# Rebalancing the PSUM evacuation and mask work across engines, and routing the softmax reciprocals through a compact DRAM buffer before broadcasting them

A Trainium2 kernel in raw Bass, reviewed for correctness before it was run.

## The reference

~~~python
import numpy as np
import jax
import jax.numpy as jnp
def _softmax(x, axis=-1):
    return jax.nn.softmax(x, axis=axis)
def _gelu(x):
    return jax.nn.gelu(x, approximate=True)
def _silu(x):
    return jax.nn.silu(x)
def _sigmoid(x):
    return jax.nn.sigmoid(x)
def _layernorm(x, axis=-1, eps=1e-05):
    m = jnp.mean(x, axis=axis, keepdims=True)
    v = jnp.var(x, axis=axis, keepdims=True)
    return (x - m) / jnp.sqrt(v + eps)
def _scatter_add(tgt, idx, src, axis=0):
    return tgt.at[idx].add(src)
def _segment_sum(src, seg, n):
    return jax.ops.segment_sum(src, seg, n)
kernel_name = 'mk_cond_seq_d2_seqx_r4_04f29e'
def setup_inputs(seed: int=0):
    np.random.seed(seed)
    _w = jnp.asarray
    def _rec_inputs():
        import jax
        import jax.numpy as jnp
        _rk = jax.random.key(seed)
        x = -0.0002928 + 1 * jax.random.normal(jax.random.fold_in(_rk, 1), (8, 512, 256), jnp.float32)
        _lenS = 512 - jax.random.randint(jax.random.fold_in(_rk, 7), (8,), 0, max(1, 512 // 4) + 1, jnp.int32)
        _lenS2 = 512 - jax.random.randint(jax.random.fold_in(_rk, 8), (8,), 0, max(1, 512 // 4) + 1, jnp.int32)
        itok_B_0_7 = jax.random.randint(jax.random.fold_in(_rk, 11), (8,), 0, 8, jnp.int32)
        itok_B_34_63 = jax.random.randint(jax.random.fold_in(_rk, 13), (8,), 34, 64, jnp.int32)
        fside_Bx16xSxS_0 = -1.47943e-05 + 1.00017 * jax.random.normal(jax.random.fold_in(_rk, 14), (8, 16, 512, 512), jnp.float32)
        _validS = jnp.arange(512)[None, :] < _lenS[:, None]
        _validS2 = jnp.arange(512)[None, :] < _lenS2[:, None]
        _causal = jnp.tril(jnp.ones((512, 512), dtype=bool))
        mask_Bx1xSxS_bk0 = jnp.logical_not(jnp.broadcast_to(_validS[:, None, None, :], (8, 1, 512, 512)))
        return (x, itok_B_0_7, itok_B_34_63, fside_Bx16xSxS_0, mask_Bx1xSxS_bk0)
    x, itok_B_0_7, itok_B_34_63, fside_Bx16xSxS_0, mask_Bx1xSxS_bk0 = _rec_inputs()
    def _L0_cond_setup():
        import jax, jax.numpy as jnp
        import numpy as np
        E, H, I = (8, 256, 1024)
        B, S = (4, 256)
        LN_EPS = 1e-12
        key = jax.random.key(seed)
        ks = jax.random.split(key, 8)
        x = jax.random.normal(ks[0], (B, S, H), dtype=jnp.float32)
        expert_idx = jax.random.randint(ks[1], (B,), 0, E, dtype=jnp.int64)
        Wi = jax.random.normal(ks[2], (E, H, I), dtype=jnp.float32) * 0.02
        bi = jnp.zeros((E, I), dtype=jnp.float32)
        Wo = jax.random.normal(ks[3], (E, I, H), dtype=jnp.float32) * 0.02
        bo = jnp.zeros((E, H), dtype=jnp.float32)
        gamma = jnp.ones((E, H), dtype=jnp.float32)
        beta = jnp.zeros((E, H), dtype=jnp.float32)
        return {'input_tensor': x, 'expert_idx': expert_idx, 'Wi': Wi, 'bi': bi, 'Wo': Wo, 'bo': bo, 'gamma': gamma, 'beta': beta}
    _L0_cond_all = _L0_cond_setup()
    _L0_cond_in = {k: v for k, v in _L0_cond_all.items() if k in ('Wi', 'bi', 'Wo', 'bo', 'gamma', 'beta')}
    del _L0_cond_all
    def _L1_cond_setup():
        import jax, jax.numpy as jnp
        import numpy as np
        import math
        D_MODEL = 256
        N_HEAD = 16
        HEAD_DIM = D_MODEL // N_HEAD
        D_FF = 1024
        NUM_STEPS = 100.0
        RESCALE = 4000.0
        EPS = 1e-05
        def _sin_emb(t):
            half = D_MODEL // 2
            x = t.astype(jnp.float32) / NUM_STEPS * RESCALE
            freqs = jnp.exp(jnp.arange(half, dtype=jnp.float32) * (-math.log(10000.0) / (half - 1)))
            e = x[:, None] * freqs[None, :]
            return jnp.concatenate([jnp.sin(e), jnp.cos(e)], axis=-1)
        def _ln(x):
            m = jnp.mean(x, axis=-1, keepdims=True)
            v = jnp.var(x, axis=-1, keepdims=True)
            return (x - m) / jnp.sqrt(v + EPS)
        def _gelu2(x):
            return x * jax.nn.sigmoid(1.702 * x)
        key = jax.random.key(seed)
        ks = jax.random.split(key, 24)
        B, S, D, F = (4, 128, D_MODEL, D_FF)
        std = 0.02
        inp = {'src': jax.random.normal(ks[0], (B, S, D), dtype=jnp.float32), 'src_mask': jax.random.randint(ks[1], (B, 1, S, S), 0, 2).astype(bool), 'timestep': jax.random.randint(ks[2], (B,), 0, 100, dtype=jnp.int32), 'attention_bias': jax.random.normal(ks[3], (B, N_HEAD, S, S), dtype=jnp.float32), 'W_ada': jax.random.normal(ks[4], (D, 2 * D), dtype=jnp.float32) * std, 'b_ada': jnp.zeros((2 * D,), dtype=jnp.float32), 'Wq': jax.random.normal(ks[5], (D, D), dtype=jnp.float32) * std, 'bq': jnp.zeros((D,), dtype=jnp.float32), 'Wk': jax.random.normal(ks[6], (D, D), dtype=jnp.float32) * std, 'bk': jnp.zeros((D,), dtype=jnp.float32), 'Wv': jax.random.normal(ks[7], (D, D), dtype=jnp.float32) * std, 'bv': jnp.zeros((D,), dtype=jnp.float32), 'Wo': jax.random.normal(ks[8], (D, D), dtype=jnp.float32) * std, 'bo': jnp.zeros((D,), dtype=jnp.float32), 'W1': jax.random.normal(ks[9], (D, F), dtype=jnp.float32) * std, 'b1': jnp.zeros((F,), dtype=jnp.float32), 'W2': jax.random.normal(ks[10], (F, D), dtype=jnp.float32) * std, 'b2': jnp.zeros((D,), dtype=jnp.float32), 'g2': jnp.ones((D,), dtype=jnp.float32), 'beta2': jnp.zeros((D,), dtype=jnp.float32)}
        return inp
    _L1_cond_all = _L1_cond_setup()
    _L1_cond_in = {k: v for k, v in _L1_cond_all.items() if k in ('W_ada', 'b_ada', 'Wq', 'bq', 'Wk', 'bk', 'Wv', 'bv', 'Wo', 'bo', 'W1', 'b1', 'W2', 'b2', 'g2', 'beta2')}
    del _L1_cond_all
    return {'x': x, 'itok_B_0_7': itok_B_0_7, 'itok_B_34_63': itok_B_34_63, 'fside_Bx16xSxS_0': fside_Bx16xSxS_0, 'mask_Bx1xSxS_bk0': mask_Bx1xSxS_bk0, 'L0_cond_Wi': _L0_cond_in['Wi'], 'L0_cond_bi': _L0_cond_in['bi'], 'L0_cond_Wo': _L0_cond_in['Wo'], 'L0_cond_bo': _L0_cond_in['bo'], 'L0_cond_gamma': _L0_cond_in['gamma'], 'L0_cond_beta': _L0_cond_in['beta'], 'L1_cond_W_ada': _L1_cond_in['W_ada'], 'L1_cond_b_ada': _L1_cond_in['b_ada'], 'L1_cond_Wq': _L1_cond_in['Wq'], 'L1_cond_bq': _L1_cond_in['bq'], 'L1_cond_Wk': _L1_cond_in['Wk'], 'L1_cond_bk': _L1_cond_in['bk'], 'L1_cond_Wv': _L1_cond_in['Wv'], 'L1_cond_bv': _L1_cond_in['bv'], 'L1_cond_Wo': _L1_cond_in['Wo'], 'L1_cond_bo': _L1_cond_in['bo'], 'L1_cond_W1': _L1_cond_in['W1'], 'L1_cond_b1': _L1_cond_in['b1'], 'L1_cond_W2': _L1_cond_in['W2'], 'L1_cond_b2': _L1_cond_in['b2'], 'L1_cond_g2': _L1_cond_in['g2'], 'L1_cond_beta2': _L1_cond_in['beta2']}
def reference(x, itok_B_0_7, itok_B_34_63, fside_Bx16xSxS_0, mask_Bx1xSxS_bk0, L0_cond_Wi, L0_cond_bi, L0_cond_Wo, L0_cond_bo, L0_cond_gamma, L0_cond_beta, L1_cond_W_ada, L1_cond_b_ada, L1_cond_Wq, L1_cond_bq, L1_cond_Wk, L1_cond_bk, L1_cond_Wv, L1_cond_bv, L1_cond_Wo, L1_cond_bo, L1_cond_W1, L1_cond_b1, L1_cond_W2, L1_cond_b2, L1_cond_g2, L1_cond_beta2):
    import jax
    import jax.numpy as jnp
    def _L0_cond_ref(input_tensor, expert_idx, Wi, bi, Wo, bo, gamma, beta):
        import jax, jax.numpy as jnp
        import numpy as np
        E, H, I = (8, 256, 1024)
        B, S = (4, 256)
        LN_EPS = 1e-12
        Wi_b = Wi[expert_idx]
        bi_b = bi[expert_idx]
        Wo_b = Wo[expert_idx]
        bo_b = bo[expert_idx]
        g_b = gamma[expert_idx]
        be_b = beta[expert_idx]
        h = jax.nn.gelu(jnp.einsum('bsh,bhi->bsi', input_tensor, Wi_b) + bi_b[:, None, :], approximate=False)
        o = jnp.einsum('bsi,bih->bsh', h, Wo_b) + bo_b[:, None, :]
        r = o + input_tensor
        mu = jnp.mean(r, axis=-1, keepdims=True)
        var = jnp.mean(jnp.square(r - mu), axis=-1, keepdims=True)
        y = (r - mu) * jax.lax.rsqrt(var + LN_EPS)
        return y * g_b[:, None, :] + be_b[:, None, :]
    def _L1_cond_ref(src, src_mask, timestep, attention_bias, W_ada, b_ada, Wq, bq, Wk, bk, Wv, bv, Wo, bo, W1, b1, W2, b2, g2, beta2):
        import jax, jax.numpy as jnp
        import numpy as np
        import math
        D_MODEL = 256
        N_HEAD = 16
        HEAD_DIM = D_MODEL // N_HEAD
        D_FF = 1024
        NUM_STEPS = 100.0
        RESCALE = 4000.0
        EPS = 1e-05
        def _sin_emb(t):
            half = D_MODEL // 2
            x = t.astype(jnp.float32) / NUM_STEPS * RESCALE
            freqs = jnp.exp(jnp.arange(half, dtype=jnp.float32) * (-math.log(10000.0) / (half - 1)))
            e = x[:, None] * freqs[None, :]
            return jnp.concatenate([jnp.sin(e), jnp.cos(e)], axis=-1)
        def _ln(x):
            m = jnp.mean(x, axis=-1, keepdims=True)
            v = jnp.var(x, axis=-1, keepdims=True)
            return (x - m) / jnp.sqrt(v + EPS)
        def _gelu2(x):
            return x * jax.nn.sigmoid(1.702 * x)
        B, S, D = src.shape
        emb = jax.nn.silu(_sin_emb(timestep)) @ W_ada + b_ada
        scale, shift = jnp.split(emb[:, None, :], 2, axis=-1)
        x = _ln(src) * (1.0 + scale) + shift
        q = (x @ Wq + bq).reshape(B, S, N_HEAD, HEAD_DIM).transpose(0, 2, 1, 3)
        k = (x @ Wk + bk).reshape(B, S, N_HEAD, HEAD_DIM).transpose(0, 2, 1, 3)
        v = (x @ Wv + bv).reshape(B, S, N_HEAD, HEAD_DIM).transpose(0, 2, 1, 3)
        scores = jnp.einsum('bhqd,bhkd->bhqk', q / math.sqrt(HEAD_DIM), k)
        scores = scores + attention_bias
        scores = jnp.where(src_mask, -jnp.inf, scores.astype(jnp.float32))
        probs = jax.nn.softmax(scores, axis=-1).astype(v.dtype)
        ctx = jnp.einsum('bhqk,bhkd->bhqd', probs, v)
        ctx = ctx.transpose(0, 2, 1, 3).reshape(B, S, D)
        x = x + (ctx @ Wo + bo)
        h = _ln(x) * g2 + beta2
        ff = _gelu2(h @ W1 + b1) @ W2 + b2
        return x + ff
    x = _L0_cond_ref(x, itok_B_0_7, L0_cond_Wi, L0_cond_bi, L0_cond_Wo, L0_cond_bo, L0_cond_gamma, L0_cond_beta)
    x = _L1_cond_ref(x, mask_Bx1xSxS_bk0, itok_B_34_63, fside_Bx16xSxS_0, L1_cond_W_ada, L1_cond_b_ada, L1_cond_Wq, L1_cond_bq, L1_cond_Wk, L1_cond_bk, L1_cond_Wv, L1_cond_bv, L1_cond_Wo, L1_cond_bo, L1_cond_W1, L1_cond_b1, L1_cond_W2, L1_cond_b2, L1_cond_g2, L1_cond_beta2)
    return x
_drawn_inputs = setup_inputs
def setup_inputs(seed=0):
    import zlib
    import numpy as np
    out = dict(_drawn_inputs(seed))
    spreads = {'L0_cond_bi': (0.0, 0.1),
     'L0_cond_bo': (0.0, 0.1),
     'L0_cond_gamma': (1.0, 0.2),
     'L0_cond_beta': (0.0, 0.1),
     'L1_cond_b_ada': (0.0, 0.1),
     'L1_cond_bq': (0.0, 0.8),
     'L1_cond_bk': (0.0, 0.8),
     'L1_cond_bv': (0.0, 0.267),
     'L1_cond_bo': (0.0, 0.1),
     'L1_cond_b1': (0.0, 0.1),
     'L1_cond_b2': (0.0, 0.1),
     'L1_cond_g2': (1.0, 0.6),
     'L1_cond_beta2': (0.0, 0.676)}
    factors = {'fside_Bx16xSxS_0': 8.0, 'L1_cond_Wq': 8.0, 'L1_cond_Wk': 8.0}
    for name, (base, spread) in spreads.items():
        noise = np.random.default_rng([zlib.crc32(name.encode()), seed]).standard_normal(out[name].shape)
        drawn = base * np.exp(spread * noise) if base else spread * noise
        out[name] = jnp.asarray(drawn.astype(out[name].dtype))
    for name, factor in factors.items():
        out[name] = (out[name] * factor).astype(out[name].dtype)
    return out
~~~

## The kernel before

This version passed the check below.

Parts that the change does not touch are left out, as marked.

~~~python
from contextlib import ExitStack
import concourse.bass as bass
from concourse import mybir
F32 = mybir.dt.float32
F32R = mybir.dt.float32r
BF16 = mybir.dt.bfloat16
I32 = mybir.dt.int32
U8 = mybir.dt.uint8
ALU = mybir.AluOpType
ACT = mybir.ActivationFunctionType
AX = mybir.AxisListType
B, S, D, I, H, HD = 8, 512, 256, 1024, 16, 16
NT = S // 128
NK = D // 128
NM = I // 128
VW = HD + 1
PT = 16 * 6
NEG = -1.0e30
BIG = 3.0e38
TERMS = [(0, 0), (0, 1), (0, 2), (1, 0), (1, 1), (1, 2), (2, 0), (2, 1)]
NP3 = len(TERMS)
KR = HD * NP3
UNITS = B * H
N = UNITS * NT
NB, NP, NS, EARLY, MORE = 5, 8, 3, 5, 21
NH = 4
LAG, XLAG, PSTEP, CLAG, SLAG, FIRST = 4, 1, 4, 2, 12, 20
ON_ACT = (0, 2, 4)
ALONE, BY_PE = 25, 6
FIRST_TILES = 3
EARLY_C = 486
QK_STEP, ROWS_AT = 6, (184, 248, 312, 376, 440)
NR = 32
MIX = [1, 1, 1, 1, 1, 2, 2, 1, 1, 1, 1, 1, 1, 1, 0]
SIDE_A, SIDE_END, SIDE_C = (1, 3), (0, 1, 1, 1, 2, 2, 2, 2), (1, 2, 3)
PI = 3.1415925
class Port:
    def __init__(self, e):
        self.e, self.passed = e, {}
    def wait_ge(self, sem, n):
        if n > self.passed.get(sem.name, 0):
            self.e.wait_ge(sem, n)
            self.passed[sem.name] = n
def rows(a):
    return a.rearrange("(t p) d -> p t d", p=128)
def kpn(a):
    return a.rearrange("(k p) n -> p k n", p=128)
def bc(a, n):
    return a.unsqueeze(1).broadcast_to([128, n, D])
def advance(steps, n):
    for _ in range(n):
        if next(steps, "end") == "end":
            return
def drain(steps):
    for _ in steps:
        pass
def turned_bank(n):
    return n % 3 if n < MORE else (n - MORE - 1) % 4
def turned_depth(n):
    return 3 if n < MORE else 4
def evac_on_act(n):
    return n < ALONE or n % 5 in ON_ACT
def evacs(n):
    full, rest = divmod(max(n + 1 - ALONE, 0), 5)
    a = min(n + 1, ALONE) + full * len(ON_ACT) + sum(i < rest for i in ON_ACT)
    return a, n + 1 - a
def on_pool(u):
    return u >= BY_PE and u % 4 != 3
def masks(u, half):
    return 2 * sum(on_pool(i) for i in range(u)) + half + 1
def program(nc, x, x_t, itok, tstep, bias, mask, Wi, bi, Wo0, bo0, gam, bet, Wada, bada, Wq, bq, Wk, bk, Wv, bv,
            Wo, bo, W1, b1, W2, b2, g2, be2, ident, freqs, out):
    with ExitStack() as ctx:
        def sem(name):
            return ctx.enter_context(nc.semaphore(name))
        def dram(name, shape, dt):
            return nc.dram_tensor(name, shape, dt, kind="Internal").ap()
        def sbuf(stack, name, shape, dt=F32):
            return stack.enter_context(nc.sbuf_tensor(f"t_{name}", shape, dt))
        def psum(stack, name, shape):
            return stack.enter_context(nc.psum_tensor(name, shape, F32))
        sc_qk = dram("sc_qk", [B, 2, NK, NP3, 128, S], BF16)
        sc_v = dram("sc_v", [B, 128, NT, H * VW], F32)
        sc_x2 = dram("sc_x2", [B, 128, NT, D], F32)
        sc_ss = dram("sc_ss", [B, 2 * D], F32)
        sc_c = dram("sc_c", [B, NK, HD, H // NK, S], F32)
        sc_d, sc_r = dram("sc_d", [B, H, S], F32), dram("sc_r", [B, NK, HD, H // NK, S], F32)
        d_id, d_it, d_c, d_w, d_xt, d_wi, d_wo, d_v, d_ss, d_ssb = (sem(f"d_{n}") for n in ("id", "it", "c", "w", "xt", "wi", "wo", "v", "ss", "ssb"))
        d_wi0 = [sem(f"d_wi0{i}") for i in range(4)]
        d_x, d_s, d_bi, d_x2 = ([sem(f"d_{n}{i}") for i in range(2)] for n in ("x", "s", "bi", "x2"))
        d_p = [[sem(f"d_p{p}{n}") for n in range(2)] for p in range(2)]
        d_b = [sem(f"d_b{i}") for i in range(NB)]
        d_q, d_m, d_vb, d_cs = ([sem(f"d_{n}{i}") for i in range(2)] for n in ("q", "m", "vb", "cs"))
        d_cw, d_rb, d_dn, d_rs = (sem(f"d_{n}") for n in ("cw", "rb", "dn", "rs"))
        d_l, d_r, d_out = ([sem(f"d_{n}{i}") for i in range(2)] for n in ("l", "r", "out"))
        p_hid, p_down, p_x2T, p_q, p_v, p_emb = (sem(f"p_{n}") for n in ("hid", "down", "x2T", "q", "v", "emb"))
        a_gelu, a_hTh, a_xTh, a_wih, a_woh, a_x2Th, a_p0, a_p1, a_wsm, a_sin = (
            sem(f"a_{n}") for n in ("gelu", "hTh", "xTh", "wih", "woh", "x2Th", "p0", "p1", "wsm", "sin"))
        v_idb, v_hTl, v_woh, v_wi0, v_wo0, v_xT0, v_x2Tl, v_r1, v_y1, v_x2, v_qr, v_v, v_wsm, v_bq, v_one, v_ang, v_exr, v_emo, v_ch = (
            sem(f"v_{n}") for n in ("idb", "hTl", "woh", "wi0", "wo0", "xT0", "x2Tl", "r1", "y1", "x2", "qr", "v", "wsm", "bq", "one", "ang", "exr", "emo", "ch"))
        v_var1, v_var2, v_var3, g_pw, g_rs1, g_rs2, g_rs3 = (sem(n) for n in ("v_var1", "v_var2", "v_var3", "g_pw", "g_rs1", "g_rs2", "g_rs3"))
        g_wil, g_wol, g_xTl, g_xb, g_p2 = (sem(f"g_{n}") for n in ("wil", "wol", "xTl", "xb", "p2"))
        p_sc, p_T, p_pv = (sem(f"p_{n}") for n in ("sc", "T", "pv"))
        a_exp, a_ev, a_cv, a_mb, a_cw = (sem(f"a_{n}") for n in ("exp", "ev", "cv", "mb", "cw"))
        v_max, v_ev, v_vz, v_rc = (sem(f"v_{n}") for n in ("max", "ev", "vz", "rc"))
        g_M, g_cw, g_na = (sem(f"g_{n}") for n in ("M", "cw", "na"))
        p_prj, p_lT, p_up, p_dn = (sem(f"p_{n}") for n in ("prj", "lT", "up", "dn"))
        a_cTh, a_lTh, a_gel2, a_fTh = (sem(f"a_{n}") for n in ("cTh", "lTh", "gel2", "fTh"))
        v_lTl, v_x3, v_hl, v_fTl, v_os = (sem(f"v_{n}") for n in ("lTl", "x3", "hl", "fTl", "os"))
        g_xbo, g_x3b, g_cm, g_cTl = (sem(f"g_{n}") for n in ("xbo", "x3b", "cm", "cTl"))
        base = ctx.enter_context(ExitStack())
        idf = sbuf(base, "idf", [128, 128])
        idb = sbuf(base, "idb", [128, 128], BF16)
        half = sbuf(base, "half", [128, NT])
        na = sbuf(base, "na", [128, B, NT])
        with ExitStack() as st:
            psH = [psum(st, f"psH{i}", [128, 512]) for i in range(NH)]
            psO = psum(st, "psO", [128, NT, D])
            psQ = [psum(st, f"psQ{i}", [128, 512]) for i in range(2)]
            wi_f, wo_f = sbuf(st, "wi_f", [128, NK, I]), sbuf(st, "wo_f", [128, NM, D])
            wi_s = [sbuf(st, f"wi{n}", [128, NK, I], F32R) for n in "hl"]
            xt = sbuf(st, "xt", [128, NK, S])
            xT = [sbuf(st, f"xT{n}", [128, NK, S], F32R) for n in "hl"]
            wo_s = [sbuf(st, f"wo{n}", [128, NM, D], F32R) for n in "hl"]
            hT = [sbuf(st, f"hT{n}", [128, NM, S], F32R) for n in "hl"]
            xs = [sbuf(st, f"x{i}", [128, NT, D]) for i in range(2)]
            itk = sbuf(st, "itk", [1, B], I32)
            tsb = sbuf(st, "tsb", [128, B], I32)
            frq = sbuf(st, "frq", [128, 1])
            em = sbuf(st, "em", [128, 8, 2 * B])
# ... lines 131 to 135 left out
            wsm = {n: [sbuf(st, f"w{n}{p}", [128, NK, D], F32R) for p in "hl"] for n in "qkv"}
            stt, mv, rs = sbuf(st, "stt", [128, NT, 6]), [sbuf(st, f"mv{i}", [128, NT, 2]) for i in range(2)], [sbuf(st, f"rs{i}", [128, NT]) for i in range(2)]
            bqk = sbuf(st, "bqk", [128, 2, NK])
            bvb = sbuf(st, "bvb", [128, D])
# ... lines 140 to 146 left out
        with ExitStack() as st:
# ... lines 148 to 163 left out
            cv = [sbuf(st, f"cv{i}", [128, 512]) for i in range(2)]
            dn, rr = (sbuf(st, n, [128, H * S // 128]) for n in ("dn", "rr"))
            ws = {"o": (Wo, NK, D), "1": (W1, NK, I), "2": (W2, NM, D)}
            wl = {n: [sbuf(st, f"cw{n}{p}", [128, k, w], F32R) for p in "hl"] for n, (_, k, w) in ws.items()}
            rb, b1c = sbuf(st, "rb", [128, 4, D]), sbuf(st, "b1c", [128, NM])
            wf = sbuf(st, "wf", [128, 512])
        with ExitStack() as st:
# ... lines 171 to 192 left out
        def qk_bank(b, n, mt):
            return psH[mt] if n and b < B - 2 else psQ[mt]
        w_chunks, load_w_at, split_w_at, at = {}, {}, {}, 104
        for w, (_, k, wd) in ws.items():
            w_chunks[w] = len(split_w_at)
            for c in range(k * wd // 512):
                load_w_at[at] = split_w_at[at + 14] = (w, c)
                at += 32
        late_stores = range(28, 28 + 12 * 12, 12)
        def sync_program(e):
            P = Port(e)
# ... lines 204 to 209 left out
            def ix(b):
                return bass.ds(expert[b], 1)
            def load_bi(b):
                load(d_bi[b % 2], bis[b % 2][:, :], bi[ix(b), :, :].rearrange("e p m -> (e p) m"))
            def load_small(b):
                for n, a in enumerate((bo0, gam, bet)):
                    load(d_s[b % 2], ob[b % 2][:, n, :], a[ix(b), :].broadcast_to([128, D]))
            def load_x(b):
                load(d_x[b % 2], xs[b % 2][:, :, :], rows(x[b]))
# ... lines 219 to 247 left out
            def store_part(b, n, a, mt):
# ... lines 249 to 252 left out
                else:
                    P.wait_ge(g_p2, 2 * b + n + 1)
                g = slice(a, NP3, 3) if n else slice(3 * a, min(3 * a + 3, NP3))
                k = len(range(NP3)[g])
                load(d_p[b % 2][n], sc_qk[b, n, mt, g].rearrange("i p s -> p i s"), parts[b % 2][n][:, a:a + 1, mt, :].broadcast_to([128, k, S]))
            def store_parts(b, a):
                for i in range(4):
# ... lines 260 to 278 left out
            load(d_w, wad[:, :, :], kpn(Wada))
            load(d_w, bad, bada.rearrange("(a n) -> a n", a=1).broadcast_to([B, 2 * D]))
            load(d_w, bqk[:, 0, :], bq)
            load(d_w, bqk[:, 1, :], bk)
            load(d_w, bvb[:, :], bv.rearrange("(a n) -> a n", a=1).broadcast_to([128, D]))
            load(d_w, wstage["q"][:, 0:NK, :], kpn(Wq))
            load(d_w, wstage["k"][:, 0:NK, :], kpn(Wk))
# ... lines 286 to 298 left out
            P.wait_ge(d_ss, 16)
            load(d_ssb, ss[:, :, :], sc_ss.unsqueeze(0).broadcast_to([128, B, 2 * D]))
            def load_bias(u):
                if u >= NB:
                    P.wait_ge(p_T, 4 * (u - NB) + 4)
                load(d_b[u % NB], bt[u % NB][:, :, :], bias[u // H, u % H])
            def load_qk(n, i):
                b, half = divmod(n, 2)
                hs = slice(2 * i, 2 * i + 2)
                P.wait_ge(p_sc, 32 * (n - 1))
                if b < 2 or n < 4:
                    for w in range(2):
                        P.wait_ge(d_p[b % 2][w], PT * (b // 2 + 1))
                for dst, w in ((qs, 0), (ks, 1)):
                    load(d_q[n % 2], dst[n % 2][:, hs, :], sc_qk[b, w, half].rearrange("i (d h) s -> (i d) h s", d=HD)[:, hs, :])
            def load_mask(b):
                P.wait_ge(a_mb, NT * b)
# ... lines 316 to 350 left out
            def attention_loads(n):
                nonlocal nextb
                while nextb < min(UNITS, n // NT + NB) and n >= 4 * (nextb - NB) + 3 + LAG + 1:
                    load_bias(nextb)
                    nextb += 1
# ... lines 356 to 365 left out
                if n in load_w_at:
# ... lines 367 to 369 left out
                    if wd > 512:
                        load(d_cw, wf[:, :], kpn(a)[:, c * 512 // wd, c * 512 % wd:c * 512 % wd + 512])
                    else:
                        load(d_cw, wf[:, :].rearrange("p (k n) -> p k n", n=wd), kpn(a)[:, c * 512 // wd:(c + 1) * 512 // wd, :])
                if n == 236:
                    for w in range(2):
                        P.wait_ge(d_p[1][w], PT * B // 2)
                if n in ROWS_AT:
                    i = ROWS_AT.index(n)
                    if i < 4:
                        load(d_rb, rb[:, i, :], (bo, g2, be2, b2)[i].rearrange("(a n) -> a n", a=1).broadcast_to([128, D]))
                    else:
                        load(d_rb, b1c[:, :], b1)
                m = n % 32 - (4 if n > 32 else FIRST)
                step = QK_STEP if n > 32 else 1
                if n < N and 0 <= m < 4 * step and m % step == 0 and n // 32 + 1 < 2 * B:
                    if n == FIRST:
                        first_stage_over()
                    load_qk(n // 32 + 1, m // step)
                if n < N and n % 64 == (22 if n < 64 else 12) and n // 64 + 1 < B:
                    load_mask(n // 64 + 1)
                if n < N and n % 64 == 28 and n // 64 + 1 < B:
                    load_v(n // 64 + 1)
                if n == EARLY_C:
                    P.wait_ge(p_sc, N - 32)
                    P.wait_ge(p_pv, UNITS // 4 - 4)
                    P.wait_ge(g_M, masks(16 * (B - 1) - 2, 1))
                    load_ctx(0)
                if n == N - 14:
                    load_x2(0)
                    load_ctx(1)
                    load_x2(1)
                m = n - LAG - CLAG - 3 * PSTEP
                if 0 <= m - 4 < N and (m - 4) % 16 == 15:
                    store_ctx((m - 4) // 16)
                if 0 <= m - 16 < N - 64 and (m - 16) % 64 == 63:
                    load_den((m - 16) // 64)
                if 0 <= m - 30 < N - 64 and (m - 30) % 64 == 63:
                    store_rec((m - 30) // 64)
            def store_ctx(gi):
                b, hg = divmod(gi, 4)
                P.wait_ge(a_cv, gi + 1)
                load(d_cs[gi % 2], sc_d[b, 4 * hg:4 * hg + 4, :], cv[gi % 2][HD:128:32, :])
                for g in range(4):
                    load(d_cs[gi % 2], sc_c[b, hg // 2, :, 4 * (hg % 2) + g, :], cv[gi % 2][32 * g:32 * g + HD, :])
            def load_den(b):
                for p in range(2):
                    P.wait_ge(d_cs[p], 80 * 2 * (b + 1))
                P.wait_ge(v_rc, b)
                load(d_dn, dn[:, :], sc_d[b].rearrange("h (c q) -> (h c) q", c=8))
            def store_rec(b):
                P.wait_ge(v_rc, b + 1)
                for k in range(NK):
                    load(d_rs, sc_r[b, k].rearrange("d h (c q) -> (h c) d q", c=8), rr[64 * k:64 * k + 64, :].unsqueeze(1).broadcast_to([64, HD, H * S // 128]))
            def load_ctx(b):
                P.wait_ge(g_cTl, b - 1)
                load(d_l[b % 2], ccs[b % 2][:, :, :], sc_c[b].rearrange("k d h s -> (d h) k s"))
                P.wait_ge(d_rs, 32 * (b + 1))
                load(d_l[b % 2], crr[b % 2][:, :, :], sc_r[b].rearrange("k d h s -> (d h) k s"))
            def load_x2(b):
                load(d_r[b % 2], cxs[b % 2][:, :, :], sc_x2[b])
            P.wait_ge(p_down, NT * B)
            for u in range(2, NB):
                load_bias(u)
            nextb, at = NB, 0
            while at < FIRST_TILES:
                attention_loads(at)
                at += 1
            steps = iter(MIX)
            for step in range(15):
                if step == 5:
                    store_parts(B - 2, 0)
                if step == 7:
                    store_v(B - 2)
                    store_parts(B - 2, 1)
                if step == 9:
                    store_x2(B - 1)
                if step == 11:
                    store_parts(B - 2, 2)
                if step == 14:
                    store_v(B - 1)
                for _ in range(MIX[step]):
                    attention_loads(at)
                    at += 1
            while at <= N + LAG - 1:
                attention_loads(at)
                at += 1
            load_ctx(2)
            P.wait_ge(v_x3, 1)
            load_x2(2)
            load_ctx(3)
            while at < N + 40:
                attention_loads(at)
                at += 1
            for b in range(B):
                if b:
                    P.wait_ge(v_os, b)
                    load(d_out[(b - 1) % 2], rows(out[b - 1]), os_[(b - 1) % 2][:, :, :])
                if b == 1:
                    load_den(B - 1)
                if b == 3:
                    store_rec(B - 1)
                if b + 3 < B:
                    P.wait_ge(v_x3, b + 2)
                    load_x2(b + 3)
                if b + 4 < B:
                    load_ctx(b + 4)
            for i in range(2):
                hs = slice(2 * i, 2 * i + 2)
                P.wait_ge(v_os, B + i)
                load(d_out[(B - 1) % 2], rows(out[B - 1])[:, hs, :], os_[(B - 1) % 2][:, hs, :])
            P.wait_ge(d_out[0], 16 * B // 2)
            P.wait_ge(d_out[1], 16 * (B // 2 + 1))
        def tensor_program(e):
            P = Port(e)
            def mm3(dst, pairs, signal, each=()):
                last = 3 * len(pairs) - 1
                for i, (lh, rh) in enumerate(pairs):
                    for w in each[i:i + 1]:
                        P.wait_ge(*w)
                    for j, (a, c) in enumerate(((0, 0), (0, 1), (1, 0))):
                        n = 3 * i + j
                        ins = e.matmul(dst, lh[a], rh[c], start=n == 0, stop=n == last)
                ins.then_inc(signal, 1)
            def hidden(b, m):
                ms = slice(m * 128, (m + 1) * 128)
                if b == 0:
                    P.wait_ge(v_wi0, m // 4 + 1)
                    P.wait_ge(g_wil, m // 4 + (m // 2) % 2)
                    P.wait_ge(v_xT0, 1)
                else:
                    P.wait_ge(g_wil, b + 2)
                    P.wait_ge(g_xTl, b)
                P.wait_ge(v_hTl, 8 * b + m - NH + 1)
                if m < NK and b > 2:
                    P.wait_ge(v_qr, 4 * (b - 3) + NK + m + 1)
                mm3(psH[m % NH][:, :], [([w[:, kk, ms] for w in wi_s], [z[:, kk, :] for z in xT]) for kk in range(NK)], p_hid)
            def down(b, t):
# ... lines 508 to 525 left out
            def qkv(b):
                for n, w in enumerate("qk"):
                    for mt in range(NK):
                        ms = slice(mt * 128, (mt + 1) * 128)
                        P.wait_ge(v_wsm, n + 1)
                        P.wait_ge(v_x2Tl, NK * (b + 1))
                        if n and b < B - 2:
                            P.wait_ge(v_hTl, 8 * (b + 2) + NH + mt + 1)
                        elif n:
# ... lines 535 to 551 left out
            def first_stage():
                for i in range(B):
                    for m in range(NM):
                        hidden(i, m)
                        if m == 3 and i >= 2:
                            turn_x2(i - 2)
                    if i >= 2:
                        drain(qkv(i - 2))
                    for t in range(NT):
                        if i == B - 1 and t == NT - 1:
                            turn_x2(B - 2)
                        down(i, t)
# ... lines 564 to 574 left out
            def scores(n):
                u, t = divmod(n, NT)
                b, h = divmod(u, H)
                g = u // 8
                s = psS[n % NS][:, :]
                P.wait_ge(v_max, n - NS + 1)
                if not on_pool(u):
                    P.wait_ge(a_mb, NT * (b + 1))
                    P.wait_ge(v_idb, 1)
# ... lines 584 to 586 left out
            def turn_p(n):
                u, t = divmod(n, NT)
                P.wait_ge(v_r1, B)
                P.wait_ge(a_exp, n + 1)
# ... lines 591 to 610 left out
            def attention(n):
# ... lines 612 to 619 left out
                for kk in range(NT):
                    m = n - LAG - CLAG - PSTEP * kk
                    if 0 <= m < N and m % 16 == 15:
                        context(m // 16, kk)
            def turn_l(b):
# ... lines 625 to 689 left out
        def scalar_program(e):
            P = Port(e)
# ... lines 692 to 756 left out
            def first_stage():
                split_xt(0)
                split_wi(0)
                for i in range(B):
                    for m in range(NM):
                        hidden(i, m)
                        if m == 3 and i >= 2:
                            turn_x2(i - 2)
                        if m == 3 and i == 0:
                            split_wo0()
                    steps = qkv(i - 2) if i >= 2 else iter(())
                    for n in range(7):
                        advance(steps, 1)
                        if n == 3 and i + 1 < B:
                            split_xt(i + 1)
                            split_wi(i + 1)
# ... lines 773 to 807 left out
            def split_w(w, c):
                cs = slice(c * 512, (c + 1) * 512)
                P.wait_ge(d_cw, 16 * (w_chunks[w] + c + 1))
                copy(wl[w][0].rearrange("p k n -> p (k n)")[:, cs], wf[:, :], a_cw)
            def attention(n):
                if n in split_w_at:
                    split_w(*split_w_at[n])
                if n < N and n // 64 + 1 < B and n % 4 == 1 and 33 <= n % 64 < 49:
                    read_mask(n // 64 + 1, n % 64 // 4 - 8)
                if 0 <= n - LAG < N and evac_on_act(n - LAG):
                    evac(n - LAG)
                if 0 <= n - XLAG < N:
                    exps(n - XLAG)
                m = n - LAG - CLAG - PSTEP * (NT - 1)
                if 0 <= m < N and m % 16 == 15:
                    context_out(m // 16)
            def high_c(b):
# ... lines 825 to 836 left out
            def up(b, m):
                f = chf[m % 3]
                k = 8 * b + m
                P.wait_ge(p_up, k + 1)
                P.wait_ge(d_rb, 80)
                P.wait_ge(v_fTl, k // 8 * 8 + m - 2 if m >= 3 else (k - 2 if b else 0))
                e.activation(f[:, :], psH2[m % 2][:, :], ACT.Gelu_apprx_sigmoid, bias=b1c[:, m:m + 1]).then_inc(a_gel2, 1)
# ... lines 844 to 846 left out
            e.dma_start(idf[:, :], ident).then_inc(d_id, 16)
            e.dma_start(tsb[:, :], tstep.rearrange("(a b) -> a b", a=1).broadcast_to([128, B])).then_inc(d_c, 16)
            e.dma_start(frq[:, :], freqs).then_inc(d_c, 16)
            P.wait_ge(g_pw, 1)
# ... lines 851 to 870 left out
            high_c(1)
            P.wait_ge(d_rb, 80)
            e.activation(warm[:, :], b1c[:, :], ACT.Gelu_apprx_sigmoid)
            while at < N + 40:
# ... lines 875 to 877 left out
            for b in range(B):
                for m in range(NM):
                    up(b, m)
                    if m == 3 and b + 2 < B:
                        high_c(b + 2)
                if b + 1 < B:
                    turn_l(b + 1)
        def vector_program(e):
            P = Port(e)
            chained = 0
            def chain(ins):
                nonlocal chained
                chained += 1
                ins.then_inc(v_ch, 1)
                return chained
            def low(dst, src, high, signal):
                e.tensor_tensor(dst, src, high.bitcast(F32), ALU.subtract).then_inc(signal, 1)
            def layernorm(src, dst, st, mv, rs, scale, shift, source, ready, varied, rooted, signal):
                P.wait_ge(*source)
                for t in range(NT):
# ... lines 898 to 913 left out
                for t in range(NT):
                    ins = e.scalar_tensor_tensor(out=dst[:, t, :], in0=dst[:, t, :], scalar=rs[:, t:t + 1], in1=shift, op0=ALU.mult, op1=ALU.add)
                    if t < NT - 1:
                        chain(ins)
# ... lines 918 to 920 left out
            def embedding():
# ... lines 922 to 940 left out
                for c in range(2):
# ... lines 942 to 949 left out
                    if c:
                        step(e.tensor_scalar(r_, r_, 1.5707963267948966, None, ALU.add))
                    e.tensor_scalar(sc_[c], r_, PI, -PI, ALU.min, ALU.max).then_inc(v_ang, 1)
                yield
                P.wait_ge(d_w, 128)
# ... lines 955 to 989 left out
            def norms(b):
# ... lines 991 to 998 left out
                def ready2():
                    P.wait_ge(p_x2T, NK * (b - 1))
                    P.wait_ge(d_x2[b % 2], 16 * (b // 2))
                    P.wait_ge(d_ssb, 16)
                yield from layernorm(r1, y1, stt, mv[0], rs[0], o[:, 1, :], o[:, 2, :], (v_r1, b + 1), ready1, (v_var1, b + 1), (g_rs1, b + 1), v_y1)
                yield from layernorm(y1, z, stt, mv[1], rs[1], ss[:, b, 0:D], ss[:, b, D:2 * D], (v_y1, b + 1), ready2, (v_var2, b + 1), (g_rs2, b + 1), v_x2)
            def qkv(b):
                for n in range(2):
# ... lines 1007 to 1013 left out
                for half in range(2):
                    for t in (2 * half, 2 * half + 1):
                        P.wait_ge(p_v, 4 * b + 2 * half + 2)
                        P.wait_ge(d_v, 16 * b)
                        P.wait_ge(d_w, 128)
                        e.tensor_tensor(v17[:, t, :, 0:HD], psQ[half][:, (t % 2) * D:(t % 2 + 1) * D].rearrange("p (h d) -> p h d", d=HD),
                                        bvb[:, :].rearrange("p (h d) -> p h d", d=HD), ALU.add).then_inc(v_v, 1)
                    yield
            def first_stage():
# ... lines 1023 to 1025 left out
                for i in (0, 2):
                    sl = slice(i * I // 4, (i + 1) * I // 4)
                    P.wait_ge(a_wih, i + 1)
                    low(wi_s[1][:, :, sl], wi_f[:, :, sl], wi_s[0][:, :, sl], v_wi0)
                e.memset(v17[:, :, :, HD:VW], 1.0).then_inc(v_one, 1)
                advance(angles, 8)
                for i in range(B):
                    side = norms(i - 1) if i else angles
                    advance(side, 1 if i else 0)
                    for m in range(NM):
                        hidden(i, m)
                        if m == 3 and i >= 2:
                            turn_x2(i - 2)
                        if i == B - 1:
                            advance(side, SIDE_END[m])
                        else:
                            advance(side, SIDE_A[0] if i and m > 3 else 0)
                        if m == (0 if i else 3):
                            split_wo(i)
# ... lines 1045 to 1049 left out
                    for t in range(NT):
                        advance(side, SIDE_A[1] if i else 0)
                        if i == 0 and t == 1:
                            advance(side, 2)
                            split_small()
                    drain(side)
            def first_stage_end():
                steps = qkv(B - 2)
                for n in range(7):
                    advance(steps, 1)
                    advance(side, 4)
                    yield
                drain(side)
                turn_x2(B - 1)
                yield
                steps = qkv(B - 1)
                for n in range(7):
                    advance(steps, 1)
                    yield
            def scores(n):
                u, t = divmod(n, NT)
                s = psS[n % NS][:, :]
                P.wait_ge(p_sc, n + 1)
                P.wait_ge(d_b[u % NB], 16 * (u // NB + 1))
                if on_pool(u):
                    P.wait_ge(g_M, masks(u, t // 2))
                P.wait_ge(a_exp, n - NR + 1)
                if n % 64 >= NR and n % NR < NT:
                    P.wait_ge(g_na, 3 * (n // 64) + 1)
                e.tensor_tensor_reduce(bt[u % NB][:, t, :], s, bt[u % NB][:, t, :], -1.0, 3.0e38, ALU.add, ALU.min, nm[:, n % NR:n % NR + 1]).then_inc(v_max, 1)
            def evac(n):
                u, t = divmod(n, NT)
                P.wait_ge(p_T, n + 1)
                if u >= NP:
                    P.wait_ge(p_pv, (u - NP) // 4 + 1)
                elif u >= EARLY:
                    P.wait_ge(v_v, NT * B)
                    P.wait_ge(g_p2, 2 * B)
                e.tensor_copy(pt[u % NP][:, :, t * 128:(t + 1) * 128], psT[turned_bank(n)][:, :, :]).then_inc(v_ev, 1)
            def reciprocals(b):
                P.wait_ge(d_dn, 16 * (b + 1))
                P.wait_ge(d_rs, 32 * b)
                e.reciprocal(rr[:, :], dn[:, :]).then_inc(v_rc, 1)
            def attention(n):
                if n == 19:
                    P.wait_ge(v_v, NT * B)
                    e.memset(psV[:, :], 0.0).then_inc(v_vz, 1)
                if n < N:
                    scores(n)
                if 0 <= n - LAG < N and not evac_on_act(n - LAG):
                    evac(n - LAG)
                m = n - LAG - CLAG - 3 * PSTEP - 26
                if 0 <= m < N - 64 and m % 64 == 63:
                    reciprocals(m // 64)
            def turn_l(b):
                for kk in range(NK):
                    P.wait_ge(a_lTh, NK * b + kk + 1)
                    low(lT[1][:, kk, :], psX2[:, kk, :], lT[0][:, kk, :], v_lTl)
            def residual(b):
                P.wait_ge(g_xbo, b + 1)
                P.wait_ge(p_prj, NT * (b + 1))
                P.wait_ge(v_os, b - 1)
                P.wait_ge(g_na, 3 * (b + 1))
                for t in range(NT):
                    ins = e.scalar_tensor_tensor(out=x3[b % 2][:, t, :], in0=psA2[:, t, :], scalar=na[:, b, t:t + 1], in1=cxs[b % 2][:, t, :], op0=ALU.add, op1=ALU.add)
                ins.then_inc(v_x3, 1)
            def norms2(b):
                def ready():
                    P.wait_ge(p_lT, b - 1)
                    P.wait_ge(d_rb, 80)
                yield from layernorm(x3[b % 2], hl[b % 2], cstt, cmv, crs, rb[:, 1, :], rb[:, 2, :], (v_x3, b + 1), ready, (v_var3, b + 1), (g_rs3, b + 1), v_hl)
            def up(b, m):
                P.wait_ge(a_fTh, 8 * b + m + 1)
                low(fT[1][:, m, :], chf[m % 3][:, :], fT[0][:, m, :], v_fTl)
            def store(b):
                P.wait_ge(p_dn, NT * (b + 1))
                P.wait_ge(g_x3b, b + 1)
                P.wait_ge(d_out[b % 2], 16 * (b // 2))
# ... lines 1128 to 1179 left out
        def gpsimd_program(e):
            P = Port(e)
# ... lines 1182 to 1221 left out
            def first_stage():
# ... lines 1223 to 1226 left out
                for i in range(B):
# ... lines 1228 to 1230 left out
                    if i:
                        root(rs[0], mv[0], 1e-12, (v_var1, i), g_rs1)
                    if i + 1 < B:
                        split_xt(i + 1)
                        split_wi(i + 1)
                    if i:
                        root(rs[1], mv[1], 1e-5, (v_var2, i), g_rs2)
                    if i >= 2:
                        if i == B - 1:
# ... lines 1240 to 1261 left out
            def attention(n):
                nonlocal nextm
                while nextm < min(UNITS, n // NT + 3) and (nextm < H or n >= 64 * (nextm // H) - 15):
                    if on_pool(nextm):
                        add_mask(nextm)
                    nextm += 1
                if n < N and n % 64 == 10:
                    read_any(n // 64)
                if n in split_w_at:
                    split_w(*split_w_at[n])
            def add_bo2(b):
                P.wait_ge(d_r[b % 2], 16 * (b // 2 + 1))
                P.wait_ge(d_rb, 80)
                e.tensor_tensor(cxs[b % 2][:, :, :], cxs[b % 2][:, :, :], bc(rb[:, 0, :], NT), ALU.add).then_inc(g_xbo, 1)
            def divide(b):
                P.wait_ge(d_l[b % 2], 32 * (b // 2 + 1))
# ... lines 1278 to 1282 left out
            def add_b2(b):
                P.wait_ge(v_hl, b + 1)
                e.tensor_tensor(x3[b % 2][:, :, :], x3[b % 2][:, :, :], bc(rb[:, 3, :], NT), ALU.add).then_inc(g_x3b, 1)
            e.memset(half[:, :], -0.5).then_inc(g_pw, 1)
            first_stage()
            nextm, at = 0, 0
            root(rs[0], mv[0], 1e-12, (v_var1, B), g_rs1)
            root(rs[1], mv[1], 1e-5, (v_var2, B), g_rs2)
            for b in (B - 2, B - 1):
                if b == B - 2:
# ... lines 1293 to 1336 left out
_INS = ["x", "itok_B_0_7", "itok_B_34_63", "fside_Bx16xSxS_0", "mask_Bx1xSxS_bk0",
# ... lines 1338 to 1341 left out
_HEADS = ["L1_cond_Wq", "L1_cond_bq", "L1_cond_Wk", "L1_cond_bk"]
_COLS = ["L0_cond_bi", "L1_cond_bq", "L1_cond_bk", "L1_cond_b1"]
def kernel(**inputs):
# ... lines 1345 to 1349 left out
    def give(name, a):
        arrays[name] = a
        args.append(nc.dram_tensor(name, a.shape, mybir.dt.from_np(a.dtype), kind="ExternalInput").ap())
    for name in _INS:
# ... lines 1354 to 1358 left out
        if name in _HEADS:
            a = np.ascontiguousarray(np.swapaxes(a.reshape(a.shape[:-1] + (NK, H // NK, HD)), -1, -2).reshape(a.shape))
        if name == "L1_cond_Wo":
            a = np.ascontiguousarray(np.swapaxes(a.reshape(NK, H // NK, HD, D), 1, 2).reshape(a.shape))
        if name in _COLS:
            a = np.ascontiguousarray(np.swapaxes(a.reshape(a.shape[:-1] + (-1, 128)), -1, -2))
# ... lines 1365 to 1367 left out
    args.insert(1, nc.dram_tensor("in_x_t", a.shape, F32, kind="ExternalInput").ap())
# ... lines 1369 to 1371 left out
    args.append(nc.dram_tensor("out_0", (B, S, D), F32, kind="ExternalOutput").ap())
    program(nc, *args)
    r = run(nc, [arrays], core_ids=[0])
    return r.results[0]["out_0"]
~~~

## The change

The change evens out engine load in the attention stage. After the first 25 tiles, ScalarE and VectorE take alternate evacuations, and GpSimd takes 13 heads of every 16 for the mask add, with TensorE keeping heads 3, 8 and 13. The reciprocals of the softmax denominators are now stored once in a compact DRAM buffer `sc_r1`. One DRAM-to-DRAM copy, `spread_rec`, then broadcasts them over the 16 head dimensions into `sc_r`, so `rr` is freed as soon as the small store lands.

~~~diff
--- before.py
+++ after.py
@@ -24,9 +24,9 @@
 N = UNITS * NT
 NB, NP, NS, EARLY, MORE = 5, 8, 3, 5, 21
 NH = 4
 LAG, XLAG, PSTEP, CLAG, SLAG, FIRST = 4, 1, 4, 2, 12, 20
-ON_ACT = (0, 2, 4)
+ON_PE = (3, 8, 13)
 ALONE, BY_PE = 25, 6
 FIRST_TILES = 3
 EARLY_C = 486
 QK_STEP, ROWS_AT = 6, (184, 248, 312, 376, 440)
@@ -58,15 +58,14 @@
     return n % 3 if n < MORE else (n - MORE - 1) % 4
 def turned_depth(n):
     return 3 if n < MORE else 4
 def evac_on_act(n):
-    return n < ALONE or n % 5 in ON_ACT
+    return n < ALONE or n % 2 == 0
 def evacs(n):
-    full, rest = divmod(max(n + 1 - ALONE, 0), 5)
-    a = min(n + 1, ALONE) + full * len(ON_ACT) + sum(i < rest for i in ON_ACT)
+    a = sum(evac_on_act(i) for i in range(n + 1))
     return a, n + 1 - a
 def on_pool(u):
-    return u >= BY_PE and u % 4 != 3
+    return u >= BY_PE and u % 16 not in ON_PE
 def masks(u, half):
     return 2 * sum(on_pool(i) for i in range(u)) + half + 1
 def program(nc, x, x_t, itok, tstep, bias, mask, Wi, bi, Wo0, bo0, gam, bet, Wada, bada, Wq, bq, Wk, bk, Wv, bv,
             Wo, bo, W1, b1, W2, b2, g2, be2, ident, freqs, out):
@@ -83,16 +82,17 @@
         sc_v = dram("sc_v", [B, 128, NT, H * VW], F32)
         sc_x2 = dram("sc_x2", [B, 128, NT, D], F32)
         sc_ss = dram("sc_ss", [B, 2 * D], F32)
         sc_c = dram("sc_c", [B, NK, HD, H // NK, S], F32)
-        sc_d, sc_r = dram("sc_d", [B, H, S], F32), dram("sc_r", [B, NK, HD, H // NK, S], F32)
+        sc_d, sc_r1 = (dram(n, [B, H, S], F32) for n in ("sc_d", "sc_r1"))
+        sc_r = dram("sc_r", [B, NK, HD, H // NK, S], F32)
         d_id, d_it, d_c, d_w, d_xt, d_wi, d_wo, d_v, d_ss, d_ssb = (sem(f"d_{n}") for n in ("id", "it", "c", "w", "xt", "wi", "wo", "v", "ss", "ssb"))
         d_wi0 = [sem(f"d_wi0{i}") for i in range(4)]
         d_x, d_s, d_bi, d_x2 = ([sem(f"d_{n}{i}") for i in range(2)] for n in ("x", "s", "bi", "x2"))
         d_p = [[sem(f"d_p{p}{n}") for n in range(2)] for p in range(2)]
         d_b = [sem(f"d_b{i}") for i in range(NB)]
         d_q, d_m, d_vb, d_cs = ([sem(f"d_{n}{i}") for i in range(2)] for n in ("q", "m", "vb", "cs"))
-        d_cw, d_rb, d_dn, d_rs = (sem(f"d_{n}") for n in ("cw", "rb", "dn", "rs"))
+        d_cw, d_rb, d_dn, d_rc, d_rs = (sem(f"d_{n}") for n in ("cw", "rb", "dn", "rc", "rs"))
         d_l, d_r, d_out = ([sem(f"d_{n}{i}") for i in range(2)] for n in ("l", "r", "out"))
         p_hid, p_down, p_x2T, p_q, p_v, p_emb = (sem(f"p_{n}") for n in ("hid", "down", "x2T", "q", "v", "emb"))
         a_gelu, a_hTh, a_xTh, a_wih, a_woh, a_x2Th, a_p0, a_p1, a_wsm, a_sin = (
             sem(f"a_{n}") for n in ("gelu", "hTh", "xTh", "wih", "woh", "x2Th", "p0", "p1", "wsm", "sin"))
@@ -405,8 +405,10 @@
                 if 0 <= m - 16 < N - 64 and (m - 16) % 64 == 63:
                     load_den((m - 16) // 64)
                 if 0 <= m - 30 < N - 64 and (m - 30) % 64 == 63:
                     store_rec((m - 30) // 64)
+                if 0 <= m - 38 < N - 64 and (m - 38) % 64 == 63:
+                    spread_rec((m - 38) // 64)
             def store_ctx(gi):
                 b, hg = divmod(gi, 4)
                 P.wait_ge(a_cv, gi + 1)
                 load(d_cs[gi % 2], sc_d[b, 4 * hg:4 * hg + 4, :], cv[gi % 2][HD:128:32, :])
@@ -418,14 +420,16 @@
                 P.wait_ge(v_rc, b)
                 load(d_dn, dn[:, :], sc_d[b].rearrange("h (c q) -> (h c) q", c=8))
             def store_rec(b):
                 P.wait_ge(v_rc, b + 1)
-                for k in range(NK):
-                    load(d_rs, sc_r[b, k].rearrange("d h (c q) -> (h c) d q", c=8), rr[64 * k:64 * k + 64, :].unsqueeze(1).broadcast_to([64, HD, H * S // 128]))
+                load(d_rc, sc_r1[b].rearrange("h (c q) -> (h c) q", c=8), rr[:, :])
+            def spread_rec(b):
+                P.wait_ge(d_rc, 16 * (b + 1))
+                load(d_rs, sc_r[b].rearrange("k d h s -> k d (h s)"), sc_r1[b].rearrange("(k h) s -> k (h s)", k=NK).unsqueeze(1).broadcast_to([NK, HD, H // NK * S]))
             def load_ctx(b):
                 P.wait_ge(g_cTl, b - 1)
                 load(d_l[b % 2], ccs[b % 2][:, :, :], sc_c[b].rearrange("k d h s -> (d h) k s"))
-                P.wait_ge(d_rs, 32 * (b + 1))
+                P.wait_ge(d_rs, 16 * (b + 1))
                 load(d_l[b % 2], crr[b % 2][:, :, :], sc_r[b].rearrange("k d h s -> (d h) k s"))
             def load_x2(b):
                 load(d_r[b % 2], cxs[b % 2][:, :, :], sc_x2[b])
             P.wait_ge(p_down, NT * B)
@@ -466,10 +470,12 @@
                     P.wait_ge(v_os, b)
                     load(d_out[(b - 1) % 2], rows(out[b - 1]), os_[(b - 1) % 2][:, :, :])
                 if b == 1:
                     load_den(B - 1)
+                if b == 2:
+                    store_rec(B - 1)
                 if b == 3:
-                    store_rec(B - 1)
+                    spread_rec(B - 1)
                 if b + 3 < B:
                     P.wait_ge(v_x3, b + 2)
                     load_x2(b + 3)
                 if b + 4 < B:
@@ -1087,9 +1093,9 @@
                     P.wait_ge(g_p2, 2 * B)
                 e.tensor_copy(pt[u % NP][:, :, t * 128:(t + 1) * 128], psT[turned_bank(n)][:, :, :]).then_inc(v_ev, 1)
             def reciprocals(b):
                 P.wait_ge(d_dn, 16 * (b + 1))
-                P.wait_ge(d_rs, 32 * b)
+                P.wait_ge(d_rc, 16 * b)
                 e.reciprocal(rr[:, :], dn[:, :]).then_inc(v_rc, 1)
             def attention(n):
                 if n == 19:
                     P.wait_ge(v_v, NT * B)
~~~

## The check

The check is the build for the chip, then a run in the instruction-level simulator with its race detector on. The run must end, and the outputs must be finite and agree with the reference within bounds. The ways it can end:

A. it passes
B. a data race: two accesses to the same memory (SBUF, PSUM or DRAM) that nothing orders, a PSUM bank conflict among them
C. a semaphore race: a wait that different increments can meet, or an increment or clear that is not ordered with a wait and can change what the wait sees
D. deadlock or hang: instructions wait on each other for ever, whether the build finds the cycle, the simulator stops, or the run times out
E. NaN or inf turns up in an output or on the way
F. wrong values: finite, but they differ from the reference by more than the check allows
G. a read of memory that was never written or still holds another tile's data, or an access out of bounds
H. the build refuses the kernel: no space, an operand or instruction that the hardware rules do not allow, or a check of the builder such as low-precision accumulation
I. the chip stops the program with an error

## The review, before the run

**Reciprocal pipeline, `d_rc`.** In the tile loop, `load_den(b)` runs at n = 64b+97, `reciprocals(b)` at 64b+107, `store_rec(b)` at 64b+111 and `spread_rec(b)` at 64b+119.
- `store_rec` waits `v_rc` ≥ b+1. `spread_rec` waits `P.wait_ge(d_rc, 16 * (b + 1))` before the next `store_rec` is issued, so `d_rc` never has two DMAs in flight.
- `rr` is protected by VectorE's `P.wait_ge(d_rc, 16 * b)`. `sc_r1[b]` is one region per batch. Both are safe.

**Reciprocal pipeline, `d_rs`.** This is the place that deserves the least trust.
- Before the change, VectorE's `P.wait_ge(d_rs, 32 * b)` in `reciprocals(b)` had a second effect. `store_rec(b)` waited for `v_rc`, so its DMAs could be issued only after all earlier `d_rs` increments had landed.
- That wait now names `d_rc`. Nothing waits on `d_rs` until `load_ctx(0)` at `EARLY_C = 486`.
- By then `spread_rec(0)` to `spread_rec(5)` have been issued at n = 119, 183, 247, 311, 375 and 439. Together they put 96 increments on one semaphore, and no wait on `d_rs` orders a later copy after an earlier one.
- `load_ctx(0)` then waits `P.wait_ge(d_rs, 16 * (b + 1))`, which is 16 out of a possible 96. Increments from `spread_rec(1)` or a later copy can meet it as well as those of `spread_rec(0)`. The waits for 32 to 96 in `load_ctx(1)` to `load_ctx(5)` have the same weakness.
- The Trainium skill's page "DMA: Bandwidth & Descriptors" says that a DMA's 16 increments arrive engine by engine, that DMAs of one queue do not complete in order, and that two DMAs in flight must not share a semaphore.
- The visible rest of the kernel keeps this rule: `d_wi0` has four semaphores, `d_b` has one per slot, `d_cs` and `d_l` are split by parity, and `d_w` is waited at its full 128.
- The copies are about 64 tiles apart, so simulated values would probably be right. The ordering of the increments is still unproven.

**Shapes of the spread copy.** The destination `k d (h s)` is [2, 16, 4096]. The source [2, 4096] is broadcast to the same shape. Head 8k+h matches both the old `rr[64 * k:64 * k + 64]` mapping and the layout of `sc_c`. Runs are 16 KiB contiguous. Safe.

**Tail.** `store_rec(B - 1)` moves to b = 2 and `spread_rec(B - 1)` to b = 3, ahead of `load_ctx(7)`, which needs `d_rs` ≥ 128 = 8·16. SyncE now waits for `v_rc` ≥ 8 before `load_x2(5)` and `load_ctx(6)`. This hangs only if VectorE's last `reciprocals` call, which is not shown, follows work that waits, directly or not, for those loads. Its denominators arrive from b = 1 and its result was formerly collected at b = 3, so that is unlikely.

**Evacuation.** `evacs(n)` is an exact count. For negative n it gives values of at most 0, which `Port.wait_ge` skips. Adjacent tiles use different `psT` banks. VectorE's first evacuation moves from n = 26 to 25, still unit 6, under the same `u >= EARLY` waits. The `p_pv` wait for unit 4g+8 is needed at step 16g+36, and the last `context(g)` is issued at 16g+33. No cycle.

**Mask split.** `masks` and `add_mask` both use `on_pool`, so `g_M` counts agree.
- Unit 15 of each batch is now on GpSimd, but the `EARLY_C` guard still names `masks(16 * (B - 1) - 2, 1)`, which stops at unit 110 and misses unit 111.
- `p_sc` ≥ 480 covers it. Scores tile 479 waited for `v_max` ≥ 477, and VectorE had by then waited on `g_M` for unit 111.
- Unit 7 is now masked by GpSimd at n = 20. Its bias load is issued at n = 16, so it does not block.
- Unit 0 of each batch, the unit `read_any` appears to depend on, keeps its path.

**Numerics.** The reciprocals are the same fp32 values, moved by copies. No new NaN source.

Chances: A 21%, B 10%, C 60%, D 5%, E 0.5%, F 1.5%, G 1%, H 0.5%, I 0.5%.

Forecast: C.

## The result

The version failed with a semaphore race.

~~~text
SemaphoreRace: SP (I-1227) waits for semaphore $143 d_rs >= 16, which can be met by SP (I-715) (incremented it to 16) and also by SP (I-1166) (incremented it to 96): on hardware the wait may pass after either.
~~~

## The repair

A later version passed the same check. Against the failing version:

~~~diff
--- before.py
+++ after.py
@@ -418,18 +418,19 @@
                 for p in range(2):
                     P.wait_ge(d_cs[p], 80 * 2 * (b + 1))
                 P.wait_ge(v_rc, b)
                 load(d_dn, dn[:, :], sc_d[b].rearrange("h (c q) -> (h c) q", c=8))
             def store_rec(b):
                 P.wait_ge(v_rc, b + 1)
                 load(d_rc, sc_r1[b].rearrange("h (c q) -> (h c) q", c=8), rr[:, :])
             def spread_rec(b):
                 P.wait_ge(d_rc, 16 * (b + 1))
+                P.wait_ge(d_rs, 16 * b)
                 load(d_rs, sc_r[b].rearrange("k d h s -> k d (h s)"), sc_r1[b].rearrange("(k h) s -> k (h s)", k=NK).unsqueeze(1).broadcast_to([NK, HD, H // NK * S]))
             def load_ctx(b):
                 P.wait_ge(g_cTl, b - 1)
                 load(d_l[b % 2], ccs[b % 2][:, :, :], sc_c[b].rearrange("k d h s -> (d h) k s"))
                 P.wait_ge(d_rs, 16 * (b + 1))
                 load(d_l[b % 2], crr[b % 2][:, :, :], sc_r[b].rearrange("k d h s -> (d h) k s"))
             def load_x2(b):
                 load(d_r[b % 2], cxs[b % 2][:, :, :], sc_x2[b])
             P.wait_ge(p_down, NT * B)
~~~

## Why

**The fault.** `d_rs` is one semaphore shared by every copy that `spread_rec` issues. In the failing version no shown wait on `d_rs` makes the copies of batches 1 to 6 follow all the earlier ones' increments; only the last copy, issued after the wait for 112 in `load_ctx(6)`, is ordered by one.

**How it was ordered before.** `store_rec` put two DMAs, 32 increments per batch, on `d_rs`. VectorE's `reciprocals(b)` held `P.wait_ge(d_rs, 32 * b)`, because the copies read `rr`. `store_rec(b)` in turn waited for `v_rc` ≥ b+1. The DMAs of batch b could therefore not be issued until all earlier increments had arrived. A wait meant to protect `rr` also kept `d_rs` in order.

**What the change did.** The store out of `rr` moved to `d_rc`, so VectorE's wait became `P.wait_ge(d_rc, 16 * b)`. That is right for `rr`. It leaves `load_ctx` as the only shown waiter on `d_rs`.

**The count.** With m = n − 18, `spread_rec(b)` runs at n = 64b + 119, that is 119, 183, 247, 311, 375 and 439 for b = 0 to 5. `load_ctx(0)` runs at n = `EARLY_C` = 486. Six copies, 6 · 16 = 96 increments, are issued before SyncE's wait for 16·(0+1) = 16.

The message matches. The waiter I-1227 asks for 16, which is `load_ctx(0)`. I-715 brought the count to 16, so it is the first copy. I-1166 brought it to 96, so it is the sixth. All are on SP, and no wait on `d_rs` orders the first copy's increments before the sixth.

`load_ctx(1)` to `load_ctx(5)` also ask for less than has been issued: 32 of 96, 48 and 64 of 112, then 80 and 96 of 112. `load_ctx(6)` and `load_ctx(7)` ask for everything issued, 112 and 128, and are sound.

**The repair.** The one added line is `P.wait_ge(d_rs, 16 * b)` in `spread_rec`. When copy b is issued, exactly b copies precede it, so the wait needs all their increments. At most one copy is then in flight, and a count of 16·(b+1) can only mean that copies 0 to b have landed.

This is a cure, not a silenced check. `spread_rec(5)` already waits for 80, so SyncE has passed the point where `sc_r[0]` was complete before it reaches `load_ctx(0)`. `Port` then drops the waits of `load_ctx(0)` to `load_ctx(4)` as already passed. `spread_rec(6)`, which waits for 96 at n = 503, does the same for `load_ctx(5)`.

**Unrelated.** `evac_on_act`, `evacs`, `ON_PE`, the shapes of the spread copy and the tail order are unchanged by the repair, and that version passed.

**Not settled.** The report shows a missing order, not a stale read. No output of the failing version is shown, so whether its values were right is unknown. The time the added wait costs is also not shown.

## On a chip

On a chip the count on `d_rs` is ambiguous too, but harm is not to be expected: `load_ctx(0)` could read `sc_r[0]` early only if the first copy were still unfinished 367 tiles after its issue. The Trainium skill's page "DMA: Bandwidth & Descriptors" says that a DMA's engines finish independently, that an HWDGE copy on k engines gets 16 − k of its increments at once, and that stale data was seen on trn2 when two DMAs in flight shared one semaphore. If the patterns are carried as written, with a leading dimension of 2, k is at most 2, so each issued copy puts at least 14 on `d_rs` before any of its own data has landed.

## The review in hindsight

The review was right, and it named the same wait the tool named. The deciding step was to ask what the replaced wait had done besides its stated job: "Before the change, VectorE's `P.wait_ge(d_rs, 32 * b)` in `reciprocals(b)` had a second effect."

From there it listed the issue points of the six copies, added them to 96 and set that against the wait for 16. Both numbers stand in the tool's message. It also saw that the distance in time makes the values probably right without supplying an order, and so put C ahead of F.

Its other closed suspicions, the `EARLY_C` guard on unit 110, the tail order and the evacuation counts, held: the repaired version keeps those lines and passed. One sentence is loose: the rest of the kernel does put several DMAs in flight on one semaphore, as the five of each `store_ctx` on `d_cs`, and there it is the wait for everything issued in `load_den` that makes the count sound. The review could have strengthened its case by noting that the copies' leading dimension of 2, if carried as written, would let most of their increments arrive at issue.

## What to carry to other kernels

When a change moves a wait to another semaphore, list everything the old wait ordered, including the DMAs that count on the old semaphore. A wait that protects a buffer may be the only thing keeping a cumulative DMA count in order.

For each wait on a DMA semaphore, add up all increments that can have been issued by the time it passes, whichever engine issues them. If the sum exceeds the threshold and the waiting engine has not already passed a sound wait for at least as much, look for what makes the earlier DMAs land before the later ones are issued; if nothing does, the order has to be added, the wait has to ask for the whole sum, or the DMAs need separate semaphores. Distance in the schedule is not an order.
